# A change to a kernel

A Trainium2 kernel in raw Bass. Each change is traced through the code before it is run; then its result is given, and at the end why.

## The inputs

From the reference program:

~~~python
kernel_name = 'mk_recurrent_d1_jaxref_r8_6560c7'
~~~

The reference program's inputs, by name, type and shape:

~~~text
L0_attn_x: float32 [8, 512, 128]
L0_attn_Wq: float32 [8, 128, 128]
L0_attn_bq: float32 [8, 128]
L0_attn_Wk: float32 [8, 128, 128]
L0_attn_bk: float32 [8, 128]
L0_attn_Wv: float32 [8, 128, 128]
L0_attn_bv: float32 [8, 128]
L0_attn_Wo: float32 [8, 128, 128]
L0_attn_bo: float32 [8, 128]
L0_attn_g1: float32 [8, 128]
L0_attn_be1: float32 [8, 128]
L0_attn_g2: float32 [8, 128]
L0_attn_be2: float32 [8, 128]
L0_attn_W1: float32 [8, 128, 512]
L0_attn_c1: float32 [8, 512]
L0_attn_W2: float32 [8, 512, 128]
L0_attn_c2: float32 [8, 128]
L0_attn_gf: float32 [128]
L0_attn_bef: float32 [128]
L0_ffn_ln_g: float32 [128]
L0_ffn_ln_b: float32 [128]
L0_ffn_bn_g: float32 [128]
L0_ffn_bn_b: float32 [128]
L0_ffn_bn_mean: float32 [128]
L0_ffn_bn_var: float32 [128]
L0_ffn_Wr: float32 [128, 8]
L0_ffn_br: float32 [8]
L0_ffn_W_down: float32 [8, 128, 64]
L0_ffn_b_down: float32 [8, 64]
L0_ffn_W_up: float32 [8, 64, 128]
L0_ffn_b_up: float32 [8, 128]
~~~

## The kernel

This version passes the check below. Parts that the changes do not touch are left out, as marked.

~~~python
import concourse.bass as bass
from concourse import mybir
from contextlib import ExitStack
P = 128
EPS = 1e-5
DEN_EPS = 1e-6
def build(nc, x, Wq, bq, Wk, bk, Wv, bv, Wo, bo, g1, be1, g2, be2, W1, c1, W2, c2, gf, bef,
          ln_g, ln_b, bn_g, bn_b, bn_mean, bn_var, Wr, br, W_down, b_down, W_up, b_up, out):
    F32 = mybir.dt.float32
    F32R = mybir.dt.float32r
    I32 = mybir.dt.int32
    ALU = mybir.AluOpType
    ACT = mybir.ActivationFunctionType
    AX = mybir.AxisListType
    SEQS, S, D = x.shape
    L = Wq.shape[0]
    F = W1.shape[2]
    FC = F // P
    DH = D // 16
    UNITS = L * SEQS
    TT = S // P
    E, _, HID = W_down.shape
# ... lines 23 to 25 left out
    with ExitStack() as ctx:
        def sb(name, shape, dt=F32):
            return ctx.enter_context(nc.sbuf_tensor(name, shape, dt))
        def ps(name, shape):
            return ctx.enter_context(nc.psum_tensor(name, shape, F32))
        def sem(name):
            return ctx.enter_context(nc.semaphore(name))
# ... lines 33 to 44 left out
        z_tm = sb("z_tm", [P, SEQS, TT, D])
        z_fm = sb("z_fm", [P, 2, S])
        vec_rows = sb("vec_rows", [4 * L, D])
        NVEC = 4 * L
        ffn_rows = sb("ffn_rows", [8, D])
        ffn_cols = sb("ffn_cols", [P, 8])
        C_LN_G, C_LN_B, C_BN_G, C_BN_B, C_BN_MEAN, C_BN_VAR = range(6)
# ... lines 52 to 75 left out
        g_att = sb("g_att", [P, D])
        g_ffn = sb("g_ffn", [P, D])
# ... lines 78 to 90 left out
        res_att = sb("res_att", [P, TT, D])
        res_ffn = sb("res_ffn", [P, 2, TT, D])
        h1 = sb("h1", [P, TT, D])
        h2 = sb("h2", [P, TT, D])
        z1_tm = sb("z1_tm", [P, TT, D])
# ... lines 96 to 107 left out
        G_PS, KV_PS, KVO_PS = small_ps[:, 0, :], small_ps[:, 1:3, :], small_ps[:, 3, :]
# ... lines 109 to 114 left out
        names = """const_ready vec_in ffn_vec_in row_in cols_ps cols_ready lv_ready ffn_cols_ps ffn_cols_ready
# ... lines 116 to 122 left out
            t2m t1m att_done h1_s st1_s mv1_s h2_s st2_s mv2_s st3_s mv3_s lnv_s rstd_s mr_s shift_s
            z1n t1_ps z1hi_s z1lo_s up gelu down z2n
            fin_in fin_bias fin_n out_sent""".split()
        s = {n: sem(n) for n in names}
        fin_h, fin_a, fin_gated, y_ready = ([sem(f"{n}{w}") for w in range(SEQS)]
                                            for n in ("fin_h", "fin_a", "fin_gated", "y_ready"))
        LOADS_A, LOADS_B = 8 * 16, 8 * 16
        def row(v, l, n):
            return v[slice(l, l + 1) if isinstance(l, int) else bass.ds(l, 1), :].to_broadcast([n, v.shape[1]])
        def load_a(sp, l):
            sp.dma_start(raw_att[:, 0, :], Wq[l]).then_inc(s["raw_a"], 16)
            sp.dma_start(raw_att[:, 1, :], Wk[l]).then_inc(s["raw_a"], 16)
            sp.dma_start(raw_att[:, 2, :], Wv[l]).then_inc(s["raw_a"], 16)
            sp.dma_start(bias_bc[:, 0:D], row(bq, l, P)).then_inc(s["raw_a"], 16)
            sp.dma_start(bias_bc[:, D:2 * D], row(bk, l, P)).then_inc(s["raw_a"], 16)
            sp.dma_start(bias_bc[:, 2 * D:3 * D], row(bv, l, P)).then_inc(s["raw_a"], 16)
            sp.dma_start(bias_bc[:, 3 * D:3 * D + F], row(c1, l, P)).then_inc(s["raw_a"], 16)
            sp.dma_start(raw_w1[:, :], W1[l]).then_inc(s["raw_a"], 16)
        def load_b(sp, l):
            sp.dma_start(raw_wo[:, :], Wo[l]).then_inc(s["raw_b"], 16)
            sp.dma_start(raw_w2[:, :, :], W2[l].rearrange("(j p) n -> p j n", p=P)).then_inc(s["raw_b"], 16)
            sp.dma_start(raw_g[:, 1, :], row(g1, l, P)).then_inc(s["raw_b"], 16)
            sp.dma_start(raw_rows[:, R_BO, :], row(bo, l, 2)).then_inc(s["raw_b"], 16)
            sp.dma_start(raw_rows[:, R_BE1, :], row(be1, l, 2)).then_inc(s["raw_b"], 16)
            sp.dma_start(raw_rows[:, R_C2, :], row(c2, l, 2)).then_inc(s["raw_b"], 16)
            if not isinstance(l, int) or l > 0:
                sp.dma_start(raw_g[:, 0, :], row(g2, l - 1, P)).then_inc(s["raw_b"], 16)
                sp.dma_start(raw_rows[:, R_BE2P, :], row(be2, l - 1, 2)).then_inc(s["raw_b"], 16)
        def loaded_b(l):
            return l * LOADS_B + 6 * 16
        def dve_affines(dve, l):
            if not isinstance(l, int) or l > 0:
                dve.wait_ge(s["xa_ps"], l)
                dve.wait_ge(s["xf_ps"], l)
            nc.vector.tensor_scalar(lv[:, :], layer_vecs[:, l, :], 1.0, None, ALU.mult).then_inc(s["aff_s"], 1)
            dve.wait_ge(s["aff_s"], l * 3 + 1)
            nc.vector.tensor_scalar(aff_att[:, :], centre[:, :], lv[:, V_G2P:V_G2P + 1], lv[:, V_BE2P:V_BE2P + 1],
                                    ALU.mult, ALU.add).then_inc(s["aff_s"], 1)
            nc.vector.tensor_scalar(aff_ffn[:, :], centre[:, :], lv[:, V_G1:V_G1 + 1], lv[:, V_BE1:V_BE1 + 1],
                                    ALU.mult, ALU.add).then_inc(s["aff_s"], 1)
        def pe_fold_att(pe, l):
            pe.wait_ge(s["raw_a"], l * LOADS_A + LOADS_A)
            pe.wait_ge(s["aff_s"], l * 3 + 3)
            nc.tensor.matmul(t_ps[:, 0:3 * D], aff_att[:, :], raw_att[:, :, :].rearrange("p a d -> p (a d)"),
                             start=True, stop=True).then_inc(s["xa_ps"], 1)
        def pe_fold_w1(pe, l):
            nc.tensor.matmul(t_ps[:, :], aff_ffn[:, :], raw_w1[:, :], start=True, stop=True).then_inc(s["xf_ps"], 1)
        def dve_fold_att(dve, l):
            dve.wait_ge(s["xa_ps"], l + 1)
            dve.wait_ge(s["bias_s"], l + 1)
            if not isinstance(l, int) or l > 0:
                dve.wait_ge(s["vo_ready"], l * 2)
            nc.vector.scalar_tensor_tensor(fold_att[:, :], bias_bc[:, 0:3 * D], 1.0 / D, t_ps[:, 0:3 * D],
                                           ALU.mult, ALU.add).then_inc(s["fold_a"], 1)
        def dve_fold_w1(dve, l):
            dve.wait_ge(s["xf_ps"], l + 1)
            if not isinstance(l, int) or l > 0:
                dve.wait_ge(s["w1_split"], l * 2)
            nc.vector.scalar_tensor_tensor(fold_w1[:, :], bias_bc[:, 3 * D:3 * D + F], 1.0 / D, t_ps[:, :],
                                           ALU.mult, ALU.add).then_inc(s["fold_f"], 1)
        def dve_split_w1(dve, l):
            dve.wait_ge(s["fold_f"], l + 1)
            if not isinstance(l, int) or l > 0:
                dve.wait_ge(s["up"], l * SEQS * FC)
            nc.vector.tensor_copy(w1_hi[:, :], fold_w1[:, :]).then_inc(s["w1_split"], 1)
            dve.wait_ge(s["w1_split"], l * 2 + 1)
            nc.vector.tensor_tensor(w1_lo[:, :], fold_w1[:, :], w1_hi[:, :].bitcast(F32),
                                    ALU.subtract).then_inc(s["w1_split"], 1)
        def pool_layer(pool, l, in_use):
            pool.wait_ge(s["raw_a"], l * LOADS_A + LOADS_A)
            pool.sem_inc(s["pool_waited"], 1)
            nc.gpsimd.tensor_scalar(bias_bc[:, 0:2 * D], bias_bc[:, 0:2 * D], 1.0, None, ALU.add).then_inc(s["bias_s"], 1)
            pool.wait_ge(s["raw_b"], loaded_b(l))
            r = l * 6
            pool.wait_ge(s["bias_s"], l + 1)
            nc.gpsimd.tensor_tensor(row_sum[:, 0, :], raw_rows[:, R_BE2P, :], raw_rows[:, R_BO, :], ALU.add).then_inc(s["row_s"], 1)
            nc.gpsimd.tensor_tensor(row_sum[:, 1, :], raw_rows[:, R_BE1, :], raw_rows[:, R_C2, :], ALU.add).then_inc(s["row_s"], 1)
            pool.wait_ge(s["row_s"], r + 2)
            nc.gpsimd.tensor_tensor(row_sum[:, 0, :], row_sum[:, 0, :], raw_g[0:2, 0, :], ALU.subtract).then_inc(s["row_s"], 1)
            nc.gpsimd.tensor_tensor(row_sum[:, 1, :], row_sum[:, 1, :], raw_g[0:2, 1, :], ALU.subtract).then_inc(s["row_s"], 1)
            pool.wait_ge(s["row_s"], r + 4)
            pool.sem_inc(s["pool_waited"], 1)
            nc.gpsimd.tensor_copy(row_hi[:, :, :], row_sum[:, :, :]).then_inc(s["row_s"], 1)
            pool.wait_ge(s["row_s"], r + 5)
            pool.sem_inc(s["pool_waited"], 1)
            nc.gpsimd.tensor_scalar(row_part[:, :, :], row_hi[:, :, :].bitcast(F32), row_sel[:, 0:1], None,
                                    ALU.mult).then_inc(s["row_s"], 1)
            pool.wait_ge(s["row_s"], r + 6)
            pool.wait_ge(s["fold_a"], l + 1)
            if in_use:
                pool.wait_ge(s["qproj"], l * SEQS)
                pool.wait_ge(s["kproj"], l * SEQS)
            pool.sem_inc(s["pool_waited"], 1)
            nc.gpsimd.tensor_copy(w_qk[:, :], fold_att[:, 0:2 * D]).then_inc(s["qk_ready"], 1)
            if in_use:
                pool.wait_ge(s["kvo_ps_s"], l * SEQS)
            pool.sem_inc(s["pool_waited"], 1)
            nc.gpsimd.tensor_copy(w_v[:, :], fold_att[:, 2 * D:3 * D]).then_inc(s["vo_ready"], 1)
            nc.gpsimd.tensor_copy(w_o[:, :], raw_wo[:, :]).then_inc(s["vo_ready"], 1)
            if in_use:
                pool.wait_ge(s["t2m"], l * SEQS)
            pool.sem_inc(s["pool_waited"], 1)
            nc.gpsimd.tensor_copy(g_att[:, :], raw_g[:, 0, :]).then_inc(s["gatt_ready"], 1)
            if in_use:
                pool.wait_ge(s["att_done"], l * SEQS)
            pool.wait_ge(s["gatt_ready"], l + 1)
            nc.gpsimd.tensor_tensor(row_att[:, :, :], row_part[:, 0, :].unsqueeze(1).to_broadcast([2, TT, D]),
                                    row_sum[:, 0, :].unsqueeze(1).to_broadcast([2, TT, D]), ALU.add).then_inc(s["ratt_ready"], 1)
            pool.wait_ge(s["ratt_ready"], l + 1)
            if in_use:
                pool.wait_ge(s["t1m"], l * SEQS)
            pool.sem_inc(s["pool_waited"], 1)
            nc.gpsimd.tensor_copy(g_ffn[:, :], raw_g[:, 1, :]).then_inc(s["gffn_ready"], 1)
            if in_use:
                pool.wait_ge(s["down"], l * SEQS)
            pool.sem_inc(s["pool_waited"], 1)
            nc.gpsimd.tensor_copy(w2_use[:, :, :], raw_w2[:, :, :]).then_inc(s["w2_ready"], 1)
            pool.wait_ge(s["w2_ready"], l * 2 + 1)
            nc.gpsimd.tensor_tensor(row_ffn[:, :, :], row_part[:, 1, :].unsqueeze(1).to_broadcast([2, TT, D]),
                                    row_sum[:, 1, :].unsqueeze(1).to_broadcast([2, TT, D]), ALU.add).then_inc(s["w2_ready"], 1)
            pool.wait_ge(s["w2_ready"], l * 2 + 2)
        x_in = [sem(f"x_in{i}") for i in range(SEQS // 2)]
        wr_sb = sb("wr_sb", [P, E])
        br_bc = sb("br_bc", [SEQS, E])
        expert_i = sb("expert_i", [SEQS, 1], I32)
        ew_down = sb("ew_down", [P, SEQS, HID])
        eb_down = sb("eb_down", [HID, SEQS])
        ew_up = sb("ew_up", [HID + 1, SEQS, D])
        e_hid = sb("e_hid", [HID + 1, 2, S])
# ... lines 252 to 270 left out
        CONSTS = 13
        STATS_GROUPS = [(i, i + 2) for i in range(0, SEQS, 2)]
        def dve_stats(dve, g):
            b0, b1 = STATS_GROUPS[g]
            for b in range(b0, b1):
                if b % 2 == 0:
                    dve.wait_ge(x_in[b // 2], 16)
                for t in range(TT):
                    nc.vector.bn_stats(st_x[:, b * TT + t, :], x_tm[:, b, t, :]).then_inc(s["bn_stats"], 1)
            for i in range(b0 * TT, b1 * TT):
                dve.wait_ge(s["bn_stats"], i + 1)
                nc.vector.bn_aggr(mv_x[:, i, :], st_x[:, i, :]).then_inc(s["stats"], 1)
        def dve_stats_of_xn(dve, g):
            i0, i1 = STATS_GROUPS[g][0] * TT, STATS_GROUPS[g][1] * TT
            dve.wait_ge(s["r_x_ready"], g + 1)
            nc.vector.tensor_tensor(v_xn[:, i0:i1], r_x[:, i0:i1], r_x[:, i0:i1], ALU.mult).then_inc(s["r_x_sq"], 1)
            dve.wait_ge(s["r_x_sq"], g + 1)
            nc.vector.tensor_tensor(v_xn[:, i0:i1], v_xn[:, i0:i1], mv_x[:, i0:i1, 1], ALU.mult).then_inc(s["v_xn_ready"], 1)
        def dve_r_f(dve, g):
            i0, i1 = STATS_GROUPS[g][0] * TT, STATS_GROUPS[g][1] * TT
            dve.wait_ge(s["r_xn_ready"], g + 1)
            nc.vector.tensor_tensor(r_f[:, i0:i1], r_xn[:, i0:i1], r_x[:, i0:i1], ALU.mult).then_inc(s["r_f_ready"], 1)
        def act_rstd_x(act, g):
            i0, i1 = STATS_GROUPS[g][0] * TT, STATS_GROUPS[g][1] * TT
            act.wait_ge(s["stats"], i1)
            nc.scalar.activation(ln_x[:, i0:i1], mv_x[:, i0:i1, 1], ACT.Ln, bias=eps_col[:, :]).then_inc(s["ln_x_s"], 1)
            act.wait_ge(s["ln_x_s"], 2 * g + 1)
            nc.scalar.activation(r_x[:, i0:i1], ln_x[:, i0:i1], ACT.Exp, scale=-0.5).then_inc(s["r_x_ready"], 1)
            act.wait_ge(s["v_xn_ready"], g + 1)
            nc.scalar.activation(ln_x[:, i0:i1], v_xn[:, i0:i1], ACT.Ln, bias=eps_col[:, :]).then_inc(s["ln_x_s"], 1)
            act.wait_ge(s["ln_x_s"], 2 * g + 2)
            nc.scalar.activation(r_xn[:, i0:i1], ln_x[:, i0:i1], ACT.Exp, scale=-0.5).then_inc(s["r_xn_ready"], 1)
        def dve_shift_x(dve, g):
            i0, i1 = STATS_GROUPS[g][0] * TT, STATS_GROUPS[g][1] * TT
            dve.wait_ge(s["r_x_ready"], g + 1)
            nc.vector.tensor_tensor(mr_x[:, i0:i1], mv_x[:, i0:i1, 0], r_x[:, i0:i1], ALU.mult).then_inc(s["mr_x_s"], 1)
            dve.wait_ge(s["mr_x_s"], g + 1)
            nc.vector.tensor_scalar(shift_x[:, i0:i1], mr_x[:, i0:i1], -1.0, 1.0, ALU.mult, ALU.add).then_inc(s["shift_x_s"], 1)
        def dve_xz(dve, b):
            dve.wait_ge(s["shift_x_s"], b // 2 + 1)
            for t in range(TT):
                i = b * TT + t
                nc.vector.tensor_scalar(z_tm[:, b, t, :], x_tm[:, b, t, :], r_x[:, i:i + 1], shift_x[:, i:i + 1],
                                        ALU.mult, ALU.add).then_inc(s["xz"], 1)
        def dve_zf(dve, b):
            dve.wait_ge(s["r_f_ready"], b // 2 + 1)
            if b >= 2:
                dve.wait_ge(s["zf_ps"], b - 1)
            for t in range(TT):
                i = b * TT + t
                nc.vector.tensor_scalar(zf_tm[:, b % 2, t * D:(t + 1) * D], x_tm[:, b, t, :], mv_x[:, i, 0:1],
                                        r_f[:, i:i + 1], ALU.subtract, ALU.mult).then_inc(s["zf"], 1)
        def zf_bank(b):
            return up_ps[0][:, :] if b in (5, 7) else down_flat
        def pe_zf_transpose(pe, b):
            pe.wait_ge(s["zf"], TT * (b + 1))
            if b >= 1:
                pe.wait_ge(s["zf_fm_s"], b if b < 5 else b - 1)
            for t in range(TT):
                last = nc.tensor.transpose(zf_bank(b)[:, t * P:(t + 1) * P], zf_tm[:, b % 2, t * D:(t + 1) * D], ident[:, :])
            last.then_inc(s["zf_ps"], 1)
        def act_zf_fm(act, b):
            act.wait_ge(s["zf_ps"], b + 1)
            if b == 0:
                act.wait_ge(s["ffn_cols_ready"], 1)
            nc.scalar.activation(zf_fm[:, b, :], zf_bank(b), ACT.Identity,
                                 scale=ffn_cols[:, C_LN_G:C_LN_G + 1], bias=ffn_cols[:, C_LN_B:C_LN_B + 1],
                                 accum_out=zf_sum[:, b:b + 1]).then_inc(s["zf_fm_s"], 1)
        def pe_cols(pe):
            pe.wait_ge(s["const_ready"], CONSTS)
            pe.wait_ge(s["vec_in"], 4 * 16)
            nc.tensor.transpose(q_ps[:, 0:NVEC], vec_rows[:, :], ident[0:NVEC, 0:NVEC]).then_inc(s["cols_ps"], 1)
        def pe_ffn_cols(pe):
            pe.wait_ge(s["ffn_vec_in"], 6 * 16)
            nc.tensor.transpose(att_flat[:, 0:6], ffn_rows[0:6, :], ident[0:6, 0:6]).then_inc(s["ffn_cols_ps"], 1)
        def dve_cols(dve):
            dve.wait_ge(s["cols_ps"], 1)
            for i, (v, first, scale) in enumerate(((V_G1, 0, 1.0), (V_BE1, 0, 1.0 / D), (V_G2P, 1, 1.0), (V_BE2P, 1, 1.0 / D))):
                nc.vector.tensor_scalar(layer_vecs[:, first:first + L, v:v + 1],
                                        q_ps[:, i * L:(i + 1) * L].rearrange("p (v l) -> p l v", l=L), scale, None,
                                        ALU.mult).then_inc(s["lv_ready"], 1)
            nc.vector.memset(layer_vecs[:, 0, V_G2P:V_G2P + 1], 1.0).then_inc(s["lv_ready"], 1)
            nc.vector.memset(layer_vecs[:, 0, V_BE2P:V_BE2P + 1], 0.0).then_inc(s["lv_ready"], 1)
            dve.wait_ge(s["lv_ready"], 6)
        def act_bn_rstd(act):
            act.wait_ge(s["ffn_cols_ready"], 1)
            nc.scalar.activation(bn_v[:, 0:1], ffn_cols[:, C_BN_VAR:C_BN_VAR + 1], ACT.Ln, bias=eps_col[:, :]).then_inc(s["bn_ln"], 1)
            act.wait_ge(s["bn_ln"], 1)
            nc.scalar.activation(bn_v[:, 1:2], bn_v[:, 0:1], ACT.Exp, scale=-0.5).then_inc(s["bn_rstd"], 1)
        def dve_batch_norm(dve):
            ch = s["bn_chain"]
            dve.wait_ge(s["zf_fm_s"], SEQS)
            dve.wait_ge(s["bn_rstd"], 1)
            nc.vector.tensor_scalar(z_bn[:, :], zf_sum[:, :], 1.0 / S, None, ALU.mult).then_inc(ch, 1)
            dve.wait_ge(ch, 1)
            nc.vector.tensor_scalar(z_bn[:, :], z_bn[:, :], ffn_cols[:, C_BN_MEAN:C_BN_MEAN + 1], bn_v[:, 1:2],
                                    ALU.subtract, ALU.mult).then_inc(ch, 1)
            dve.wait_ge(ch, 2)
            nc.vector.tensor_scalar(z_bn[:, :], z_bn[:, :], ffn_cols[:, C_BN_G:C_BN_G + 1],
                                    ffn_cols[:, C_BN_B:C_BN_B + 1], ALU.mult, ALU.add).then_inc(ch, 1)
        def pe_logits(pe):
            pe.wait_ge(s["bn_chain"], 3)
            pe.wait_ge(s["row_in"], 32)
            nc.tensor.matmul(down_flat[0:SEQS, 0:E], z_bn[:, :], wr_sb[:, :], start=True, stop=True).then_inc(s["logit_ps"], 1)
        def act_softmax(act):
            act.wait_ge(s["logit"], 3)
            nc.scalar.activation(lg_e[:, :], lg[:, :], ACT.Exp, bias=r_cols[:, 0:1],
                                 accum_out=r_cols[:, 1:2]).then_inc(s["softmax_e"], 1)
        def pe_gate_bc(pe):
            pe.wait_ge(s["gate_diag"], 1)
            nc.tensor.matmul(down_flat[:, 0:SEQS], ones[0:SEQS, :], gate_d[:, :], start=True, stop=True).then_inc(s["gate_ps"], 1)
        def dve_route(dve):
            lgs = s["logit"]
# ... lines 384 to 408 left out
        def pe_expert_down(pe, b):
            if b == 0:
                pe.wait_ge(s["expert_in"], SEQS * 64)
            if b >= 2:
                pe.wait_ge(s["e_hid_s"], b - 1)
            if b == 0:
                pe.wait_ge(s["den_sb"], UNITS)
            if b == 1:
                pe.wait_ge(s["kvo_sb"], UNITS)
            nc.tensor.matmul(e_down_bank[b % 2][0:HID, :], ew_down[:, b, :], zf_fm[:, b, :], start=True, stop=True).then_inc(s["e_down"], 1)
        def dve_expert_relu(dve, b):
            dve.wait_ge(s["e_down"], b + 1)
            if b >= 2:
                dve.wait_ge(s["e_up"], b - 1)
            nc.vector.tensor_scalar(e_hid[0:HID, b % 2, :], e_down_bank[b % 2][0:HID, :], eb_down[:, b:b + 1], 0.0,
                                    ALU.add, ALU.max).then_inc(s["e_hid_s"], 1)
        def pe_expert_up(pe, b):
            pe.wait_ge(s["e_hid_s"], b + 1)
            if b >= 2:
                pe.wait_ge(s["gated"], b - 1)
            elif b == 1:
                pe.wait_ge(s["h1_s"], UNITS)
            for t in range(TT):
                last = nc.tensor.matmul(e_up_bank[b % 2][:, t, :],
                                        e_hid[:, b % 2, t * P:(t + 1) * P], ew_up[:, b, :], start=True, stop=True)
            last.then_inc(s["e_up"], 1)
        def act_expert_silu(act, b):
            act.wait_ge(s["e_up"], b + 1)
            if b == 0:
                act.wait_ge(s["gate_bc_ready"], 1)
            nc.scalar.activation(gate_tm[:, b, :, :], e_up_bank[b % 2][:, :, :], ACT.Silu,
                                 scale=gate_bc[:, b:b + 1]).then_inc(s["gated"], 1)
        def is_unit(u):
            return not isinstance(u, int) or 0 <= u < UNITS
        def is_final(u):
            return isinstance(u, int) and UNITS - SEQS <= u < UNITS
        def after_first(u):
            return not isinstance(u, int) or u > 0
        def is_layer(l):
            return not isinstance(l, int) or l < L
        def cols8(ln1, ln2, fin):
            used = [i for i, on in enumerate((ln1, ln2, fin)) if on]
            return slice(used[0] * TT, used[-1] * TT + TT)
        def tile(flat, t):
            return flat[:, t * P:(t + 1) * P]
        def z_ready(engine, u):
            if isinstance(u, int) and u < SEQS:
                engine.wait_ge(s["xz"], TT * (u + 1))
            else:
                engine.wait_ge(s["z2n"], TT * (u - SEQS + 1))
        def pe_state_transpose(pe, u, b):
            z_ready(pe, u)
            for t in range(TT):
                last = nc.tensor.transpose(t_ps[:, t * P:(t + 1) * P], z_tm[:, b, t, :], ident[:, :])
            last.then_inc(s["t2_ps"], 1)
        def pe_k(pe, u, b):
            pe.wait_ge(s["zfm"], u + 1)
            if after_first(u):
                pe.wait_ge(s["kphi"], u)
            for t in range(TT):
                last = nc.tensor.matmul(k_ps[:, t, :], z_fm[:, b % 2, t * P:(t + 1) * P], w_qk[:, D:2 * D], start=True, stop=True)
            last.then_inc(s["kproj"], 1)
        def pe_q(pe, u, b):
            if after_first(u):
                pe.wait_ge(s["den_sb"], u)
            nc.tensor.matmul(q_ps[:, :], w_qk[:, 0:D], z_fm[:, b % 2, :], start=True, stop=True).then_inc(s["qproj"], 1)
        def pe_kz(pe, u, b):
            pe.wait_ge(s["kphi"], u + 1)
            if after_first(u):
                pe.wait_ge(s["kvo_sb"], u)
            for t in range(TT):
                last = nc.tensor.matmul(G_PS, z_tm[:, b, t, :], k_phi[:, t, :], start=(t == 0), stop=(t == TT - 1))
            last.then_inc(s["g_ps_s"], 1)
        def pe_kv_ksum(pe, u):
            pe.wait_ge(s["g_sb_s"], u + 1)
            nc.tensor.matmul(KV_PS[:, 0, :], w_v[:, :], g_sb[:, :], start=True, stop=True)
            nc.tensor.matmul(KV_PS[:, 1, :], g_sb[:, :], mean_f32[:, :], start=True, stop=True).then_inc(s["kv_ps_s"], 1)
        def pe_den(pe, u):
            pe.wait_ge(s["blk_s"], u + 1)
            pe.wait_ge(s["qphi"], u + 1)
            nc.tensor.matmul(q_ps[:, :], blk[:, 1, :], q_phi[:, :], start=True, stop=True).then_inc(s["den_ps"], 1)
        def pe_kvo(pe, u):
            nc.tensor.matmul(KVO_PS, blk[:, 0, :], w_o[:, :], start=True, stop=True).then_inc(s["kvo_ps_s"], 1)
        def pe_att(pe, u):
            if after_first(u):
                pe.wait_ge(s["h1_s"], u)
            nc.tensor.matmul(att_flat, ones_r[:, :], row_att[:, :, :].rearrange("p t d -> p (t d)"), start=True, stop=False)
            pe.wait_ge(s["kvo_sb"], u + 1)
            pe.wait_ge(s["qn"], u + 1)
            for t in range(TT):
                last = nc.tensor.matmul(att_ps[:, t, :], q_n[:, t * P:(t + 1) * P], kvo[:, :], start=False, stop=(t == TT - 1))
            last.then_inc(s["att_done"], 1)
        def pe_z1_transpose(pe, u, state_copies):
            pe.wait_ge(s["z1n"], TT * (u + 1))
            pe.wait_ge(s["zfm"], state_copies)
            for t in range(TT):
                last = nc.tensor.transpose(t_ps[:, t * P:(t + 1) * P], z1_tm[:, t, :], ident[:, :])
            last.then_inc(s["t1_ps"], 1)
        def pe_up(pe, u, chunks):
            if chunks[0] == 0:
                pe.wait_ge(s["z1lo_s"], u + 1)
            for j in chunks:
                if after_first(u) or j >= 2:
                    pe.wait_ge(s["gelu"], u * FC + j - 1)
                w_hi, w_lo = w1_hi[:, j * P:(j + 1) * P], w1_lo[:, j * P:(j + 1) * P]
                nc.tensor.matmul(up_ps[j % 2][:, :], w_hi, z1_hi[:, :], start=True, stop=False)
                nc.tensor.matmul(up_ps[j % 2][:, :], w_lo, z1_hi[:, :], start=False, stop=False)
                nc.tensor.matmul(up_ps[j % 2][:, :], w_hi, z1_lo[:, :], start=False, stop=True).then_inc(s["up"], 1)
        def pe_down(pe, u, chunks):
            if chunks[0] == 0:
                if after_first(u):
                    pe.wait_ge(s["h2_s"], u)
                nc.tensor.matmul(down_flat, ones_r[:, :], row_ffn[:, :, :].rearrange("p t d -> p (t d)"), start=True, stop=False)
            for j in chunks:
                pe.wait_ge(s["gelu"], u * FC + j + 1)
                for t in range(TT):
                    last = nc.tensor.matmul(down_ps[:, t, :], hid[:, j, t * P:(t + 1) * P], w2_use[:, j, :],
                                            start=False, stop=(j == FC - 1 and t == TT - 1))
            if chunks[-1] == FC - 1:
                last.then_inc(s["down"], 1)
        def stages(l, b):
            p = l * SEQS + b
            return p, is_unit(p), is_unit(p - 1), is_unit(p - 2), is_unit(p - 3), is_unit(p + 1), is_unit(p + 2)
# ... lines 532 to 584 left out
        def act_gelu(act, u, chunks):
            if after_first(u):
                act.wait_ge(s["down"], u)
            for j in chunks:
                act.wait_ge(s["up"], u * FC + j + 1)
                nc.scalar.activation(hid[:, j, :], up_ps[j % 2][:, :], ACT.Gelu).then_inc(s["gelu"], 1)
        def act_rstd(act, p, ln1, ln2, fin):
            c = cols8(ln1, ln2, fin)
            if ln1:
# ... lines 594 to 608 left out
        def act_den(act, p):
            act.wait_ge(s["den_ps"], p + 1)
            if after_first(p):
                act.wait_ge(s["rden_s"], p)
            nc.scalar.activation(den[:, :], q_ps[:, :], ACT.Ln, bias=den_eps_col[:, :]).then_inc(s["den_sb"], 1)
            act.wait_ge(s["den_sb"], p + 1)
            if after_first(p):
                act.wait_ge(s["qn"], p)
            nc.scalar.activation(rden[:, :], den[:, :], ACT.Exp, scale=-1.0).then_inc(s["rden_s"], 1)
        def act_k_exp(act, u):
            act.wait_ge(s["kproj"], u + 1)
            if after_first(u):
                act.wait_ge(s["kphi"], u)
            nc.scalar.activation(k_e[:, :, :], k_ps[:, :, :], ACT.Relu, scale=-1.0, bias=ones[:, 0:1]).then_inc(s["krel"], 1)
            act.wait_ge(s["krel"], u + 1)
            nc.scalar.activation(k_e[:, :, :], k_e[:, :, :], ACT.Exp, scale=-1.0).then_inc(s["kexp"], 1)
        def act_q_exp(act, u):
            act.wait_ge(s["qproj"], u + 1)
            if after_first(u):
                act.wait_ge(s["qphi"], u)
            nc.scalar.activation(q_e[:, :], q_ps[:, :], ACT.Relu, scale=-1.0, bias=ones[:, 0:1]).then_inc(s["qrel"], 1)
            act.wait_ge(s["qrel"], u + 1)
            nc.scalar.activation(q_e[:, :], q_e[:, :], ACT.Exp, scale=-1.0).then_inc(s["qexp"], 1)
        def act_z1_hi(act, u):
            act.wait_ge(s["t1_ps"], u + 1)
            if after_first(u):
                act.wait_ge(s["up"], u * FC)
                act.wait_ge(s["z1lo_s"], u)
            nc.scalar.activation(z1_hi[:, :], t_ps[:, :], ACT.Identity).then_inc(s["z1hi_s"], 1)
        def act_norm2(act, p, v, b):
            act.wait_ge(s["shift_s"], p)
            for t in range(TT):
                i = TT + t
                nc.scalar.activation(z_tm[:, b, t, :], h2[:, t, :], ACT.Identity, scale=rstd[:, i:i + 1],
                                     bias=shift[:, i:i + 1]).then_inc(s["z2n"], 1)
        def act_state_copy(act, u, b):
            act.wait_ge(s["t2_ps"], u + 1)
            if after_first(u) and after_first(u - 1):
                act.wait_ge(s["qproj"], u - 1)
                act.wait_ge(s["kproj"], u - 1)
            nc.scalar.activation(z_fm[:, b % 2, :], t_ps[:, :], ACT.Identity).then_inc(s["zfm"], 1)
        def act_period(act, l, b, between=None):
            p, att, ln1, ffn, ln2, proj, state = stages(l, b)
            fin = isinstance(p, int) and is_final(p - 4)
            if ffn:
                act_gelu(act, p - 2, range(FC))
                nc.scalar.preload_act_table_set("natural_log_exp_and_others")
            if ln1 or ln2 or fin:
                act_rstd(act, p, ln1, ln2, fin)
            if att:
                act_den(act, p)
            if proj:
                act_k_exp(act, p + 1)
            if ln1:
                act_z1_hi(act, p - 1)
            if proj:
                act_q_exp(act, p + 1)
            if is_unit(p - 1) and (not isinstance(p, int) or p != 1):
                nc.scalar.preload_act_table_set("gelu_and_others")
            if between:
# ... lines 669 to 673 left out
        def dve_h1(dve, u):
            dve.wait_ge(s["att_done"], u + 1)
            dve.wait_ge(s["t2m"], u + 1)
            if after_first(u):
                dve.wait_ge(s["z1n"], TT * u)
            nc.vector.tensor_tensor(h1[:, :, :], att_ps[:, :, :], res_att[:, :, :], ALU.add).then_inc(s["h1_s"], 1)
        def dve_h2(dve, u, b):
            dve.wait_ge(s["down"], u + 1)
            dve.wait_ge(s["t1m"], u + 1)
            if after_first(u):
                dve.wait_ge(s["z2n"], TT * u)
            nc.vector.tensor_tensor(h2[:, :, :], down_ps[:, :, :], res_ffn[:, b % 2, :, :], ALU.add).then_inc(s["h2_s"], 1)
        def dve_norm_stats(dve, h, first, ready, count, st_s, mv_s, done):
            dve.wait_ge(ready, count)
            for t in range(TT):
                nc.vector.bn_stats(st[:, first + t, :], h[:, t, :]).then_inc(s[st_s], 1)
            dve.wait_ge(s[st_s], TT * done + TT)
            dve.sem_inc(s["dve_waited"], 1)
            for t in range(TT):
                nc.vector.bn_aggr(mv[:, first + t, :], st[:, first + t, :]).then_inc(s[mv_s], 1)
        def dve_shift(dve, p, ln1, ln2, fin):
            c = cols8(ln1, ln2, fin)
            dve.wait_ge(s["rstd_s"], p)
            nc.vector.tensor_tensor(m_r[:, c], mv[:, c, 0], rstd[:, c], ALU.mult).then_inc(s["mr_s"], 1)
            dve.wait_ge(s["mr_s"], p)
            if is_unit(p - 4):
                dve.wait_ge(s["z2n"], TT * (p - 3))
            nc.vector.tensor_scalar(shift[:, c], m_r[:, c], -1.0, 1.0, ALU.mult, ALU.add).then_inc(s["shift_s"], 1)
        def dve_norm1(dve, p, u):
            dve.wait_ge(s["shift_s"], p)
            if after_first(u):
                dve.wait_ge(s["t1_ps"], u)
                dve.wait_ge(s["t1m"], u)
            for t in range(TT):
                nc.vector.tensor_scalar(z1_tm[:, t, :], h1[:, t, :], rstd[:, t:t + 1], shift[:, t:t + 1],
                                        ALU.mult, ALU.add).then_inc(s["z1n"], 1)
        def dve_z1_lo(dve, u):
            dve.wait_ge(s["z1hi_s"], u + 1)
            nc.vector.tensor_tensor(z1_lo[:, :], t_ps[:, :], z1_hi[:, :].bitcast(F32), ALU.subtract).then_inc(s["z1lo_s"], 1)
        def dve_res_att(dve, u, b):
            if after_first(u):
                dve.wait_ge(s["h1_s"], u)
            z_ready(dve, u)
            nc.vector.tensor_tensor(res_att[:, :, :], z_tm[:, b, :, :], g_att[:, :].unsqueeze(1).to_broadcast([P, TT, D]),
                                    ALU.mult).then_inc(s["t2m"], 1)
        def dve_res_ffn(dve, u, b):
            dve.wait_ge(s["z1n"], TT * (u + 1))
            if after_first(u) and after_first(u - 1):
                dve.wait_ge(s["h2_s"], u - 1)
            nc.vector.tensor_tensor(res_ffn[:, b % 2, :, :], z1_tm[:, :, :], g_ffn[:, :].unsqueeze(1).to_broadcast([P, TT, D]),
                                    ALU.mult).then_inc(s["t1m"], 1)
        def dve_g_copy(dve, u):
            dve.wait_ge(s["g_ps_s"], u + 1)
            nc.vector.tensor_copy(g_sb[:, :], G_PS).then_inc(s["g_sb_s"], 1)
        def dve_blocks(dve, u):
            dve.wait_ge(s["kv_ps_s"], u + 1)
            nc.vector.tensor_tensor(blk[:, :, :], KV_PS, head_mask[:, :].unsqueeze(1).to_broadcast([P, 2, P]),
                                    ALU.mult).then_inc(s["blk_s"], 1)
        def dve_kvo(dve, u):
            dve.wait_ge(s["kvo_ps_s"], u + 1)
            nc.vector.tensor_copy(kvo[:, :], KVO_PS).then_inc(s["kvo_sb"], 1)
        def dve_q_n(dve, u):
            dve.wait_ge(s["rden_s"], u + 1)
            nc.vector.tensor_tensor(q_n[:, :], q_phi[:, :], rden[:, :], ALU.mult).then_inc(s["qn"], 1)
        def dve_k_phi(dve, u):
            dve.wait_ge(s["kexp"], u + 1)
            nc.vector.tensor_scalar(k_e[:, :, :], k_e[:, :, :], -1.0, 1.0, ALU.add, ALU.add).then_inc(s["tk"], 1)
            dve.wait_ge(s["tk"], u + 1)
            nc.vector.tensor_tensor(k_phi[:, :, :], k_ps[:, :, :], k_e[:, :, :], ALU.max).then_inc(s["kphi"], 1)
        def dve_q_phi(dve, u):
            dve.wait_ge(s["qexp"], u + 1)
            nc.vector.tensor_scalar(q_e[:, :], q_e[:, :], -1.0, 1.0, ALU.add, ALU.add).then_inc(s["tq"], 1)
            dve.wait_ge(s["tq"], u + 1)
            if after_first(u):
                dve.wait_ge(s["qn"], u)
            nc.vector.tensor_tensor(q_phi[:, :], q_ps[:, :], q_e[:, :], ALU.max).then_inc(s["qphi"], 1)
        def final_h(ns, engine, w):
            engine.wait_ge(s["z2n"], TT * (UNITS - SEQS + w + 1))
            engine.wait_ge(s["fin_bias"], 2)
            ns.tensor_tensor(z_tm[:, w], z_tm[:, w], fin_bc[:, 0, :].unsqueeze(1).to_broadcast([P, TT, D]), ALU.mult).then_inc(fin_h[w], 1)
            engine.wait_ge(fin_h[w], 1)
            ns.tensor_tensor(z_tm[:, w], z_tm[:, w], fin_bc[:, 1, :].unsqueeze(1).to_broadcast([P, TT, D]), ALU.add).then_inc(fin_h[w], 1)
        def dve_final_norm(dve, p, w):
            dve.wait_ge(s["shift_s"], p)
            for t in range(TT):
                i = 2 * TT + t
                nc.vector.tensor_scalar(z_tm[:, w, t, :], z_tm[:, w, t, :], rstd[:, i:i + 1], shift[:, i:i + 1],
                                        ALU.mult, ALU.add).then_inc(s["fin_n"], 1)
        def final_affine(ns, engine, w):
            engine.wait_ge(s["fin_n"], TT * (w + 1))
            ns.tensor_tensor(z_tm[:, w], z_tm[:, w], fin_bc[:, 2, :].unsqueeze(1).to_broadcast([P, TT, D]), ALU.mult).then_inc(fin_a[w], 1)
            engine.wait_ge(fin_a[w], 1)
            ns.tensor_tensor(z_tm[:, w], z_tm[:, w], fin_bc[:, 3, :].unsqueeze(1).to_broadcast([P, TT, D]), ALU.add).then_inc(fin_a[w], 1)
        def dve_final_gate(dve, w):
            dve.wait_ge(s["gated"], w + 1)
            dve.wait_ge(fin_a[w], 2)
            nc.vector.tensor_tensor(gate_tm[:, w], gate_tm[:, w], z_tm[:, w], ALU.mult).then_inc(fin_gated[w], 1)
        def final_residual(ns, engine, w):
            engine.wait_ge(fin_gated[w], 1)
            ns.tensor_tensor(gate_tm[:, w], gate_tm[:, w], x_tm[:, w], ALU.add).then_inc(y_ready[w], 1)
        POOL_FINALS = 6
        def dve_period(dve, l, b, early=None, between=None):
            p, att, ln1, ffn, ln2, proj, state = stages(l, b)
            fin = isinstance(p, int) and is_final(p - 4)
            if early:
                early()
            if ln1:
                dve_h1(dve, p - 1)
                dve_norm_stats(dve, h1, 0, s["h1_s"], p, "st1_s", "mv1_s", p - 1)
            if att:
                dve_g_copy(dve, p)
            if ln2:
                dve_norm_stats(dve, h2, TT, s["h2_s"], p - 2, "st2_s", "mv2_s", p - 3)
            if att:
                if b == 0:
                    dve.wait_ge(s["gatt_ready"], l + 1)
                dve_res_att(dve, p, b)
                dve_blocks(dve, p)
            if fin:
                w = p - 4 - UNITS + SEQS
                dve_norm_stats(dve, z_tm[:, w], 2 * TT, fin_h[w], 2, "st3_s", "mv3_s", w)
            if b == 1 and (not isinstance(l, int) or 0 < l < L):
                dve_split_w1(dve, l)
            if b == 4 and is_layer(l + 1):
                dve_fold_att(dve, l + 1)
            if b == 5 and is_layer(l + 1):
                dve_fold_w1(dve, l + 1)
            if between:
                between()
            if att:
                dve_kvo(dve, p)
            if ln1 or ln2 or fin:
                dve_shift(dve, p, ln1, ln2, fin)
            if ln1:
                dve_norm1(dve, p, p - 1)
            if att:
                dve_q_n(dve, p)
            if proj:
                dve_k_phi(dve, p + 1)
            if ln1:
                if b == 1:
                    dve.wait_ge(s["gffn_ready"], l + 1)
                dve_res_ffn(dve, p - 1, b - 1)
            if fin:
                dve_final_norm(dve, p, w)
            if ln1:
                dve_z1_lo(dve, p - 1)
            if proj:
                dve_q_phi(dve, p + 1)
            if ffn:
                dve_h2(dve, p - 2, b)
            if b == 3 and is_layer(l + 1):
                dve_affines(dve, l + 1)
        with nc.Block() as block:
            @block.sync
            def _(sp):
                def load_x(i):
                    sp.dma_start(x_tm[:, 2 * i:2 * i + 2, :, :], x_dram[:, 2 * i:2 * i + 2]).then_inc(x_in[i], 16)
# ... lines 832 to 841 left out
                sp.dma_start(wr_sb[:, :], Wr).then_inc(s["row_in"], 16)
                sp.dma_start(br_bc[:, :], br.rearrange("(a n) -> a n", a=1).to_broadcast([SEQS, E])).then_inc(s["row_in"], 16)
                for i, v in enumerate((g2, be2)):
                    sp.dma_start(fin_bc[:, i, :], row(v, L - 1, P)).then_inc(s["fin_in"], 16)
                for i, v in enumerate((gf, bef)):
                    sp.dma_start(fin_bc[:, 2 + i, :], v.rearrange("(a n) -> a n", a=1).to_broadcast([P, D])).then_inc(s["fin_in"], 16)
                sp.wait_ge(s["fold_a"], 1)
                sp.wait_ge(s["fold_f"], 1)
# ... lines 850 to 853 left out
                for b in range(SEQS):
# ... lines 855 to 858 left out
                    sp.dma_start(ew_up[HID:HID + 1, b, :], b_up[bass.ds(e, 1)]).then_inc(s["expert_in"], 16)
                with sp.Fori(2, L) as l:
                    sp.wait_ge(s["fold_a"], l)
                    sp.wait_ge(s["fold_f"], l)
# ... lines 863 to 870 left out
            def _(pool):
# ... lines 872 to 877 left out
                nc.gpsimd.iota(expert_m8[:, :], pattern=[[1, E]], base=-E, channel_multiplier=0,
                               allow_small_or_imprecise_dtypes=True).then_inc(c, 1)
                pool.wait_ge(c, 6)
                nc.gpsimd.affine_select(out=ident[:, :], in_=ident[:, :], pattern=[[-1, P]], compare_op=ALU.not_equal,
# ... lines 882 to 885 left out
                nc.gpsimd.affine_select(out=head_mask[:, :], in_=head_mask[:, :], pattern=[[DH, D // DH], [0, DH]],
                                        compare_op=ALU.is_ge, fill=0.0, base=DH - 1, channel_multiplier=-1).then_inc(c, 1)
                nc.gpsimd.tensor_tensor(centre[:, :], ident[:, :], mean_f32[:, :], ALU.subtract).then_inc(c, 1)
                pool.wait_ge(c, 10)
                nc.gpsimd.memset(e_hid[HID:HID + 1, :, :], 1.0).then_inc(c, 1)
                pool.wait_ge(c, 11)
                nc.gpsimd.iota(row_sel[:, :], pattern=[[0, 1]], base=0, channel_multiplier=-1,
                               allow_small_or_imprecise_dtypes=True).then_inc(c, 1)
                pool.wait_ge(c, 12)
                nc.gpsimd.tensor_copy(ones_r[:, :], ones[0:2, :]).then_inc(c, 1)
                pool.wait_ge(c, CONSTS)
                nc.gpsimd.memset(raw_g[:, 0, :], 1.0).then_inc(c, 1)
                pool.wait_ge(c, CONSTS + 1)
                nc.gpsimd.memset(raw_rows[:, R_BE2P, :], 0.0).then_inc(c, 1)
                pool.wait_ge(c, CONSTS + 2)
                pool_layer(pool, 0, False)
                with pool.Fori(1, L) as l:
                    pool_layer(pool, l, True)
                pool.wait_ge(s["fin_in"], 4 * 16)
                nc.gpsimd.tensor_tensor(fin_bc[:, 1, :], fin_bc[:, 1, :], fin_bc[:, 0, :], ALU.subtract).then_inc(s["fin_bias"], 1)
                nc.gpsimd.tensor_tensor(fin_bc[:, 3, :], fin_bc[:, 3, :], fin_bc[:, 2, :], ALU.subtract).then_inc(s["fin_bias"], 1)
                for w in range(POOL_FINALS + 1):
                    if w < POOL_FINALS:
                        final_h(nc.gpsimd, pool, w)
                    if w >= 1:
                        final_affine(nc.gpsimd, pool, w - 1)
                for w in range(POOL_FINALS):
                    final_residual(nc.gpsimd, pool, w)
            @block.tensor
            def _(pe):
                pe_cols(pe)
                pe_state_transpose(pe, 0, 0)
                pe.wait_ge(s["zfm"], 1)
                pe_fold_att(pe, 0)
                pe_ffn_cols(pe)
                pe.wait_ge(s["lv_ready"], 6)
                pe_period(pe, -1, SEQS - 1)
                pe.wait_ge(s["zfm"], 2)
# ... lines 924 to 935 left out
                for b in range(2, SEQS):
                    pe_period(pe, 0, b)
                with pe.Fori(1, L - 1) as l:
                    for b in range(SEQS):
                        pe_period(pe, l, b)
# ... lines 941 to 969 left out
                def late_copies():
                    act_zf_fm(act, 4)
                    act_rstd_x(act, 3)
# ... lines 973 to 1013 left out
                def stats_and_zf():
                    dve_zf(dve, 1)
                    dve_xz(dve, 3)
                    dve_stats(dve, 2)
# ... lines 1018 to 1024 left out
                def within_period_1():
                    dve_zf(dve, 4)
                    dve_stats(dve, 3)
                    dve_xz(dve, 5)
# ... lines 1029 to 1047 left out
                def relus(i, n):
                    for b in range(i, n):
                        dve_expert_relu(dve, b)
# ... lines 1051 to 1068 left out
NAMES = ("x", "Wq", "bq", "Wk", "bk", "Wv", "bv", "Wo", "bo", "g1", "be1", "g2", "be2", "W1", "c1", "W2", "c2",
         "gf", "bef")
FFN_NAMES = ("ln_g", "ln_b", "bn_g", "bn_b", "bn_mean", "bn_var", "Wr", "br", "W_down", "b_down", "W_up", "b_up")
def kernel(**inputs):
# ... lines 1073 to 1077 left out
    for name in [f"L0_attn_{n}" for n in NAMES] + [f"L0_ffn_{n}" for n in FFN_NAMES]:
        a = np.ascontiguousarray(inputs[name])
        arrays[f"in_{name}"] = a
        args.append(nc.dram_tensor(f"in_{name}", a.shape, mybir.dt.from_np(a.dtype), kind="ExternalInput").ap())
    shape = inputs["L0_attn_x"].shape
    out = nc.dram_tensor("out_y", shape, mybir.dt.float32, kind="ExternalOutput").ap()
# ... lines 1084 to 1087 left out
~~~

## The check

Each version is built for the chip and then run in the instruction-level simulator with its race detector on. The run must end, and the outputs must be finite and agree with the reference within bounds. A version can fail by a data race, a semaphore race, a deadlock, NaN or inf, wrong values, a read of memory that it has not written, or a refusal by the build. The simulator fills memory that was never written with NaN and refuses most reads of bytes that still belong to an earlier tile.

## Change 1, to the kernel above

~~~diff
--- before.py
+++ after.py
@@ -188,7 +188,7 @@
             dve.wait_ge(s["w1_split"], l * 2 + 1)
             nc.vector.tensor_tensor(w1_lo[:, :], fold_w1[:, :], w1_hi[:, :].bitcast(F32),
                                     ALU.subtract).then_inc(s["w1_split"], 1)
-        def pool_layer(pool, l, in_use):
+        def pool_rows(pool, l):
             pool.wait_ge(s["raw_a"], l * LOADS_A + LOADS_A)
             pool.sem_inc(s["pool_waited"], 1)
             nc.gpsimd.tensor_scalar(bias_bc[:, 0:2 * D], bias_bc[:, 0:2 * D], 1.0, None, ALU.add).then_inc(s["bias_s"], 1)
@@ -208,12 +208,14 @@
             nc.gpsimd.tensor_scalar(row_part[:, :, :], row_hi[:, :, :].bitcast(F32), row_sel[:, 0:1], None,
                                     ALU.mult).then_inc(s["row_s"], 1)
             pool.wait_ge(s["row_s"], r + 6)
+        def pool_qk(pool, l, in_use):
             pool.wait_ge(s["fold_a"], l + 1)
             if in_use:
                 pool.wait_ge(s["qproj"], l * SEQS)
                 pool.wait_ge(s["kproj"], l * SEQS)
             pool.sem_inc(s["pool_waited"], 1)
             nc.gpsimd.tensor_copy(w_qk[:, :], fold_att[:, 0:2 * D]).then_inc(s["qk_ready"], 1)
+        def pool_vo(pool, l, in_use):
             if in_use:
                 pool.wait_ge(s["kvo_ps_s"], l * SEQS)
             pool.sem_inc(s["pool_waited"], 1)
@@ -223,16 +225,18 @@
                 pool.wait_ge(s["t2m"], l * SEQS)
             pool.sem_inc(s["pool_waited"], 1)
             nc.gpsimd.tensor_copy(g_att[:, :], raw_g[:, 0, :]).then_inc(s["gatt_ready"], 1)
+        def pool_row_att(pool, l, in_use):
             if in_use:
                 pool.wait_ge(s["att_done"], l * SEQS)
-            pool.wait_ge(s["gatt_ready"], l + 1)
             nc.gpsimd.tensor_tensor(row_att[:, :, :], row_part[:, 0, :].unsqueeze(1).to_broadcast([2, TT, D]),
                                     row_sum[:, 0, :].unsqueeze(1).to_broadcast([2, TT, D]), ALU.add).then_inc(s["ratt_ready"], 1)
             pool.wait_ge(s["ratt_ready"], l + 1)
+        def pool_g_ffn(pool, l, in_use):
             if in_use:
                 pool.wait_ge(s["t1m"], l * SEQS)
             pool.sem_inc(s["pool_waited"], 1)
             nc.gpsimd.tensor_copy(g_ffn[:, :], raw_g[:, 1, :]).then_inc(s["gffn_ready"], 1)
+        def pool_w2(pool, l, in_use):
             if in_use:
                 pool.wait_ge(s["down"], l * SEQS)
             pool.sem_inc(s["pool_waited"], 1)
@@ -710,18 +714,41 @@
         def dve_z1_lo(dve, u):
             dve.wait_ge(s["z1hi_s"], u + 1)
             nc.vector.tensor_tensor(z1_lo[:, :], t_ps[:, :], z1_hi[:, :].bitcast(F32), ALU.subtract).then_inc(s["z1lo_s"], 1)
-        def dve_res_att(dve, u, b):
-            if after_first(u):
-                dve.wait_ge(s["h1_s"], u)
-            z_ready(dve, u)
-            nc.vector.tensor_tensor(res_att[:, :, :], z_tm[:, b, :, :], g_att[:, :].unsqueeze(1).to_broadcast([P, TT, D]),
+        def pool_res_att(pool, u, b):
+            z_ready(pool, u)
+            if after_first(u):
+                pool.wait_ge(s["h1_s"], u)
+            nc.gpsimd.tensor_tensor(res_att[:, :, :], z_tm[:, b, :, :], g_att[:, :].unsqueeze(1).to_broadcast([P, TT, D]),
                                     ALU.mult).then_inc(s["t2m"], 1)
-        def dve_res_ffn(dve, u, b):
-            dve.wait_ge(s["z1n"], TT * (u + 1))
+        def pool_res_ffn(pool, u, b):
             if after_first(u) and after_first(u - 1):
-                dve.wait_ge(s["h2_s"], u - 1)
-            nc.vector.tensor_tensor(res_ffn[:, b % 2, :, :], z1_tm[:, :, :], g_ffn[:, :].unsqueeze(1).to_broadcast([P, TT, D]),
+                pool.wait_ge(s["h2_s"], u - 1)
+            pool.wait_ge(s["z1n"], TT * (u + 1))
+            nc.gpsimd.tensor_tensor(res_ffn[:, b % 2, :, :], z1_tm[:, :, :], g_ffn[:, :].unsqueeze(1).to_broadcast([P, TT, D]),
                                     ALU.mult).then_inc(s["t1m"], 1)
+        def pool_period(pool, l, b):
+            p = l * SEQS + b
+            in_use = not isinstance(l, int) or l > 0
+            if b == 0 and is_unit(p):
+                pool.wait_ge(s["gatt_ready"], l + 1)
+            if is_unit(p):
+                pool_res_att(pool, p, b)
+            if b == 0 and is_unit(p) and in_use:
+                pool_row_att(pool, l, True)
+            if b == 1 and is_layer(l) and in_use:
+                pool_g_ffn(pool, l, True)
+                pool.wait_ge(s["gffn_ready"], l + 1)
+            if b == 2 and is_unit(p) and in_use:
+                pool_w2(pool, l, True)
+            if is_unit(p - 1):
+                pool_res_ffn(pool, p - 1, (b - 1) % SEQS)
+            if is_layer(l + 1):
+                if b == 3:
+                    pool_rows(pool, l + 1)
+                if b == 6:
+                    pool_qk(pool, l + 1, True)
+                if b == SEQS - 1:
+                    pool_vo(pool, l + 1, True)
         def dve_g_copy(dve, u):
             dve.wait_ge(s["g_ps_s"], u + 1)
             nc.vector.tensor_copy(g_sb[:, :], G_PS).then_inc(s["g_sb_s"], 1)
@@ -785,9 +812,6 @@
             if ln2:
                 dve_norm_stats(dve, h2, TT, s["h2_s"], p - 2, "st2_s", "mv2_s", p - 3)
             if att:
-                if b == 0:
-                    dve.wait_ge(s["gatt_ready"], l + 1)
-                dve_res_att(dve, p, b)
                 dve_blocks(dve, p)
             if fin:
                 w = p - 4 - UNITS + SEQS
@@ -810,10 +834,6 @@
                 dve_q_n(dve, p)
             if proj:
                 dve_k_phi(dve, p + 1)
-            if ln1:
-                if b == 1:
-                    dve.wait_ge(s["gffn_ready"], l + 1)
-                dve_res_ffn(dve, p - 1, b - 1)
             if fin:
                 dve_final_norm(dve, p, w)
             if ln1:
@@ -898,13 +918,27 @@
                 pool.wait_ge(c, CONSTS + 1)
                 nc.gpsimd.memset(raw_rows[:, R_BE2P, :], 0.0).then_inc(c, 1)
                 pool.wait_ge(c, CONSTS + 2)
-                pool_layer(pool, 0, False)
-                with pool.Fori(1, L) as l:
-                    pool_layer(pool, l, True)
+                pool_rows(pool, 0)
+                pool_qk(pool, 0, False)
+                pool_vo(pool, 0, False)
+                pool.wait_ge(s["gatt_ready"], 1)
+                pool_row_att(pool, 0, False)
+                pool_g_ffn(pool, 0, False)
+                pool.wait_ge(s["gffn_ready"], 1)
+                pool_w2(pool, 0, False)
+                for b in range(SEQS):
+                    pool_period(pool, 0, b)
+                with pool.Fori(1, L - 1) as l:
+                    for b in range(SEQS):
+                        pool_period(pool, l, b)
+                for b in range(4):
+                    pool_period(pool, L - 1, b)
                 pool.wait_ge(s["fin_in"], 4 * 16)
                 nc.gpsimd.tensor_tensor(fin_bc[:, 1, :], fin_bc[:, 1, :], fin_bc[:, 0, :], ALU.subtract).then_inc(s["fin_bias"], 1)
                 nc.gpsimd.tensor_tensor(fin_bc[:, 3, :], fin_bc[:, 3, :], fin_bc[:, 2, :], ALU.subtract).then_inc(s["fin_bias"], 1)
                 for w in range(POOL_FINALS + 1):
+                    if w >= 1 and w + 3 <= SEQS:
+                        pool_period(pool, L - 1 + (w + 3) // SEQS, (w + 3) % SEQS)
                     if w < POOL_FINALS:
                         final_h(nc.gpsimd, pool, w)
                     if w >= 1:
~~~

### Trace

1. The diff, hunk by hunk.
 - `pool_layer` is split into `pool_rows`, `pool_qk`, `pool_vo`, `pool_row_att`, `pool_g_ffn` and `pool_w2`. The bodies are unchanged, except that `pool.wait_ge(s["gatt_ready"], l + 1)` leaves the row_att part.
 - `dve_res_att` and `dve_res_ffn` become `pool_res_att` and `pool_res_ffn`. They touch res_att, res_ffn, z_tm, z1_tm, g_att, g_ffn, t2m and t1m.
 - `pool_period` is new and schedules these pieces by (l, b).
 - `dve_period` loses both residual calls and the gatt_ready and gffn_ready waits.
 - The Pool body now runs setup, layer 0, a Fori, four periods of the last layer, and then the finals interleaved with the remaining periods.

2. Operand legality. `nc.gpsimd.tensor_tensor(res_att..., z_tm[:, b, :, :], g_att...to_broadcast, ALU.mult)` and the res_ffn form name only `sb(...)` tensors. The Trainium skill's PSUM page bars GpSimd from PSUM, and none is touched here. The shapes [P, TT, D] match on all operands. With S = TT*P, FC chunks of P and a [P, 2, TT, D] res_ffn, `b % 2` stays in range. Legal.

3. Does Pool see finished inputs? z_tm: `z_ready(pool, u)` waits xz >= TT*(u+1) in layer 0 and z2n >= TT*(u-SEQS+1) later. For l=1, b=0 that is u=8 and z2n >= TT, which is unit 0's norm2. z1_tm: z1n >= TT*(u+1). g_att: gatt_ready >= l+1 at b == 0. g_ffn: `pool.wait_ge(s["gffn_ready"], l + 1)` at b == 1, before res_ffn of unit l*SEQS, and in setup for layer 0. The GPSIMD page warns that consecutive Pool instructions do not synchronise the cores; these explicit waits meet that. The moved gatt wait stands earlier on the same queue, both in setup and at b == 0. Inputs are closed.

4. Do DVE readers wait for Pool's results now that program order is gone? `dve_h1` keeps `dve.wait_ge(s["t2m"], u + 1)`. `dve_h2` keeps `dve.wait_ge(s["t1m"], u + 1)`. Both were already explicit.
 Slots: DVE at period p reads res_ffn[b % 2] for unit p-2, while Pool writes (b-1) % SEQS for unit p-1. At b=0 that is 7 % 2 = 1, and the next period b=1 reads slot 0 while b=2 reads slot 0 for unit l*SEQS. Unit l*SEQS-1 is read at b=1, which is slot 1. Parities agree.

5. Could a writer overtake a Pool read or an unread result?
 - res_att(u) waits h1_s >= u, so h1(u-1) has read it.
 - res_ffn(u) waits h2_s >= u-1, so h2(u-2) has read that slot.
 - z1_tm: `dve_norm1` waits `t1m >= u`, so res_ffn(u-1) is finished.
 - z_tm: ACT's `act_norm2` for a unit follows shift_s, which follows that unit's h1, and h1 waits t2m. The order is transitive through semaphores.
 - g_att: `pool_vo` waits t2m >= (l+1)*SEQS. g_ffn: t1m >= l*SEQS, met by the res_ffn(l*SEQS-1) issued at b == 0.

6. Row buffers: `pool_rows(l+1)` at b == 3 overwrites row_sum and row_part. Their readers are row_att (ends with a ratt_ready wait) at b == 0 or in setup, and row_ffn (ends with w2_ready >= l*2+2) at b == 2 or in setup. Both complete first. row_sum for layer l+1 then stays untouched until (l+1, 2). No overwrite.

7. Deadlock in a middle layer, with U = l*SEQS.
 - Period 2: res_att(U+2) needs h1_s >= U+2, from DVE h1(U+1) at the start of its period 2, which needs t2m >= U+2 (Pool period 1). `pool_w2` needs down >= U, unit U-1, whose DVE h2 is in period 1. res_ffn(U+1) needs z1n from DVE period 2, whose norm1 needs t1m >= U+1, from Pool period 1.
 - Period 3: `pool_rows(l+1)` needs raw_a and raw_b. DVE reaches `dve_fold_att` in period 4 needing h1(U+3), hence res_att(U+3), issued before rows. bias_s is raised before the raw_b wait, so DVE's fold does not hang on raw_b.
 - Period 6: `pool_qk` needs fold_a >= l+2 (DVE period 4) and qproj, kproj >= U+8. Unit U+7 is projected in period 6, as `proj` concerns p+1; its den_sb and kphi predecessors need no later Pool work.
 - Period 7: `pool_vo` needs kvo_ps_s >= U+8, unit U+7 in that period. The next layer's work follows.
 No backward edge appears.

8. What of SP? Its waits before `load_b` and around the expert loads are partly left out. The printed facts: the order rows, qk, vo, row_att, g_ffn, w2 within each layer is the same as before, so counts keep their meaning; w2 of layer l precedes rows of l+1. For layer 2, raw_a comes after the expert loop, yet DVE at (1, 4) reaches its fold without needing a Pool instruction behind `pool_rows(2)`: h1 of (1, 3) needs only res_att of (1, 3), issued earlier. For layer 1, the printed lines cannot settle whether raw_b precedes the expert loop; this leaves a residual doubt and no finding.

9. First trips. At (0, 0), is_unit(-1) is false, so res_ffn is skipped. (0, 1) gives res_ffn(0, 0). `in_use` is false at l=0, so setup's row_att, g_ffn and w2 are not repeated. xz(u) was awaited by DVE's own res_att(u) in period u, so it is issued no later than that, before h1(u) in period u+1. Pool's wait can be met.

10. Last layer, U0 = UNITS-8. Periods 0 to 3 run, then final_h(0) waits for z2n of U0. That norm2 is in period 3 (unit p-3), needing h1(U0+2), with t2m from Pool period 2. Met.
 - w=1: period 4 first. DVE period 4 waits fin_h[0] >= 2, already issued at w=0. res_att(U0+4) needs h1(U0+3), and res_ffn(U0+3) needs z1n from DVE period 4. final_h(1) needs z2n in period 4; final_affine(0) needs fin_n from DVE period 4. All met.
 - w=4: (w+3)=7, period 7, last res_att, t2m reaches UNITS.
 - w=5: 8 // SEQS = 1, so `pool_period(L, 0)`: p = UNITS is no unit, res_ffn(UNITS-1, 7) alone is issued. DVE period 8 needs fin_h[4], from w=4. Met; t1m reaches UNITS, which the last h2 awaits.
 - w=6: 9 > 8, no period; only final_affine(5).
 Every unit gets exactly one residual of each kind.

11. Semaphore ownership: t2m and t1m are now raised only by Pool, and every printed wait names a cumulative count. No count has two raisers. Removed DVE waits gatt_ready and gffn_ready guarded only the removed instructions. Nothing else leaned on them in the printed lines.

12. Weighing. No fault was found. The riskiest access is Pool's read of z_tm against ACT's later norm2 write, closed by `dve.wait_ge(s["t2m"], u + 1)` in `dve_h1`. The riskiest schedule is the interleaved finals, closed by issuing period w+3 before final_h(w). What remains is a deadlock through unseen SP or PE waits. The forecast is a pass.

Verdict before the run: it passes the check (chance of passing: 86 in 100).

### Result

The version passed the check. It also gave the right result on a Trainium2 chip.

## Why change 1 passed

A near version deadlocked:

~~~text
DeadlockException: Deadlock detected!
simulate(): machine quiescent with 13 timeline(s) still parked — deadlock:
  The program has branches, so an instruction said to be still to come may never run.
  Core 0: DVE is stuck at I-6043 (EventSemaphore, just before kernel.py:683): t2m (Sem178) is 60 and must be >= 61. Everything found on this core that adds to it has run; PL I-728 (TensorTensor, kernel.py:721) is the last in program order.
  Core 0: SP is stuck at I-357 (DMACopy, kernel.py:888): y_ready0 (Sem229) is 0 and must be >= 1. PL I-790 (TensorTensor, kernel.py:800) would add 1, but comes 22 instructions after I-750, where PL is stuck.
[cut]
~~~

From that version to this one:

~~~diff
--- before.py
+++ after.py
@@ -939,5 +939,5 @@
                 for w in range(POOL_FINALS + 1):
                     if w >= 1 and w + 3 <= SEQS:
-                        pool_period(pool, L + (w + 3) // SEQS, (w + 3) % SEQS)
+                        pool_period(pool, L - 1 + (w + 3) // SEQS, (w + 3) % SEQS)
                     if w < POOL_FINALS:
                         final_h(nc.gpsimd, pool, w)
~~~

The easiest break is the tail. The last layer's final four residual periods are interleaved with the final-norm work on Pool's single queue. `dve_h1` waits `dve.wait_ge(s["t2m"], u + 1)`, so each unit needs its own `pool_res_att`. `pool_period(pool, L - 1 + (w + 3) // SEQS, (w + 3) % SEQS)` keeps this right: w = 1 to 4 gives layer L-1, b = 4 to 7, and w = 5 gives (L, 0), which issues only the last res_ffn. Each call stands before `final_h(w)`.

The near version wrote `L + (w + 3) // SEQS`. For w = 1 to 4 it then has p >= UNITS + 4, `is_unit(p)` and `is_unit(p - 1)` are false, and nothing is issued. The message fits: `t2m` is 60, must be >= 61, and "Everything found on this core that adds to it has run". Sixty is seven layers of eight units plus four periods, so the missing residual is that of unit 60, in `dve_h1`. The message puts Pool at I-750 but does not print that instruction; likely it is in `final_h(2)`, whose z2n needs the DVE period that is stuck. The rule, that a wait cannot pass without enough increments, comes from the code and the message.

The moved reads are ordered by `z_ready`, z1n, t2m and t1m waits in the code.

The trace in hindsight. The forecast was right. Step 10 decided it: it ran w = 1, 4, 5 and 6 and found every unit given one residual of each kind, which is exactly what the near version lacks.

Step 4, "the next period b=1 reads slot 0", is false: `b % 2` is 1, as its own later sentence says. Step 6, row_sum "then stays untouched until (l+1, 2)", is false: `pool_row_att` reads it at (l+1, 0), and the next write is at (l+1, 3).

Step 8 rested on left-out SP lines, including where layer 2's raw_a is loaded. The pass settles its doubt about raw_b and the expert loop, and step 12's about unseen SP and PE waits, as far as deadlock in this run.

To carry over. When per-unit work moves to another engine's queue and its last trips are interleaved with a tail loop, evaluate the layer and unit index for each tail trip, and count that every unit's increment is issued before the instruction that waits on what depends on it.
